# A change to a kernel

A Trainium2 kernel in raw Bass. Each change is traced through the code before it is run; then its result is given, and at the end why.

## The inputs

From the reference program:

~~~python
kernel_name = 'mk_adj_ffn_d1_adj_r2_1cf44f'
~~~

The reference program's inputs, by name, type and shape:

~~~text
x: float32 [32, 256, 128]
adj: float32 [256, 256]
L0_gnn_W_lin: float32 [128, 128]
L0_gnn_W_val: float32 [128, 128]
L0_gnn_a: float32 [4, 32]
L0_gnn_W_out: float32 [128, 128]
L0_gnn_src: int32 [256]
L0_gnn_dst: int32 [256]
L0_ffn_Wr: float32 [128, 8]
L0_ffn_br: float32 [8]
L0_ffn_W1: float32 [8, 128, 256]
L0_ffn_b1: float32 [8, 256]
L0_ffn_W2: float32 [8, 256, 128]
L0_ffn_b2: float32 [8, 128]
L0_ffn_gamma: float32 [128]
L0_ffn_beta: float32 [128]
~~~

## The kernel

This version passes the check below. Parts that the changes do not touch are left out, as marked.

~~~python
import concourse.bass as bass
from concourse import mybir
from contextlib import ExitStack
def gnn_moe_program(nc, x, adj, nets, a_row, router, w1, w2, edges_row, edges_col, br, biases, gamma, beta, out):
    f32 = mybir.dt.float32
    f32r = mybir.dt.float32r
    i32 = mybir.dt.int32
    u32 = mybir.dt.uint32
    ALU = mybir.AluOpType
    ACT = mybir.ActivationFunctionType
    AX = mybir.AxisListType
    ACTIVATION, VECTOR = mybir.EngineType.Activation, mybir.EngineType.DVE
    P = 128
    B, N, D = x.shape
    C = N // P
    E = edges_row.shape[1]
    K = E // P
    H = 4
    DH = D // H
    X = br.shape[0]
    F = w1.shape[1] // X
    FC = F // P
    EW = F
    assert EW == FC * D
    TOP = 2
    ROWS = B * H
    G = 2
    NP = B // G
    T = G * C
    CAPACITY = float(-(-B * N * 5 // 4 // X))
    SLOPE = 0.2
    LN_EPS = 1e-5
    LOG_EPS = 1e-8
    LOW = -1e30
    ctx = ExitStack()
    with ctx:
        def sb(name, shape, dt=f32):
            return ctx.enter_context(nc.sbuf_tensor(name, shape, dt))
        def sem(name):
            return ctx.enter_context(nc.semaphore(name))
# ... lines 41 to 52 left out
        a_sb = sb("a_sb", [P, D])
# ... lines 54 to 69 left out
        before = sb("before", [P, K * E])
# ... lines 71 to 93 left out
        z_lo = sb("z_lo", [P, 2 * T * D], f32r)
        gathered = sb("gathered", [P, 2 * G * 2 * E])
        q_low = sb("q_low", [P, 2 * G * E])
        act_q = sb("act_q", [P, 2 * G * E])
        av = sb("av", [P, 2 * G * K * D])
        target_hot, adj_pick = av[:, 0:K * N], av[:, K * N:2 * K * N]
        yT = sb("yT", [P, 2 * G * N])
        u = sb("u", [P, 2 * T * D])
        weighed = u
        logits_e = sb("logits_e", [P, K * ROWS])
        scan = sb("scan", [ROWS, E])
# ... lines 105 to 116 left out
        expertT = sb("expertT", [X, (TOP + 1) * B])
        weight_bc = sb("weight_bc", [P, B * 2 * TOP])
        offsets_i = sb("offsets_i", [P, B * TOP], i32)
        b1_sel = sb("b1_sel", [P, FC * TOP * B])
        b2_mix = sb("b2_mix", [P, B])
        w1_sel = sb("w1_sel", [P, 2 * G * TOP * 2 * EW], f32r)
        w2_sel = gathered
        hT = sb("hT", [P, 2 * G * TOP * FC * N])
        sT = yT
        w1_sb = hT
        uT_hi, uT_lo = z_hi, z_lo
        centred = q_low
        psum = ctx.enter_context(nc.psum_tensor("psum", [P, 8 * 512], f32))
        banks = [psum[:, n * 512:(n + 1) * 512] for n in range(8)]
        XCH = 8
        s_edges, s_nets, s_adj, s_route_in, s_w1_in, s_w2_in = (sem(n) for n in (
            "s_edges", "s_nets", "s_adj", "s_route_in", "s_w1_in", "s_w2_in"))
        s_x = [sem(f"s_x_in{n}") for n in range(XCH)]
        s_const, s_ident, s_prep, s_prep_pe, s_sorted, s_hots, s_adj_pe, s_adj_dve, s_log = (
            sem(n) for n in ("s_const", "s_ident", "s_prep", "s_prep_pe", "s_sorted", "s_hots",
                             "s_adj_pe", "s_adj_dve", "s_log"))
        s_same, s_mm, s_z_act, s_shift1, s_weighed, s_mult = (sem(n) for n in (
            "s_same", "s_mm", "s_z_act", "s_shift1", "s_weighed", "s_mult"))
        s_stats, s_mv, s_ve, s_rstd, s_z, s_zhi, s_zlo, s_G, s_gt, s_vp, s_vs, s_lr, s_e = (
            sem(n) for n in ("s_stats", "s_mv", "s_ve", "s_rstd", "s_z", "s_zhi", "s_zlo", "s_G", "s_gt",
                             "s_vp", "s_vs", "s_lr", "s_e"))
        s_sm, s_sm_pe, s_sm_act = sem("s_sm"), sem("s_sm_pe"), sem("s_sm_act")
        s_av, s_y, s_ys, s_o, s_x1, s_shift, s_u_dve, s_u_act, s_t, s_ut = (
            sem(n) for n in ("s_av", "s_y", "s_ys", "s_o", "s_x1", "s_shift", "s_u_dve", "s_u_act", "s_t", "s_ut"))
        s_rt, s_rt_pe, s_rt_act = sem("s_rt"), sem("s_rt_pe"), sem("s_rt_act")
        s_w1_hi, s_w1_lo, s_uhi, s_ulo, s_xb = (sem(n) for n in ("s_w1_hi", "s_w1_lo", "s_uhi", "s_ulo", "s_xb"))
        s_w1, s_w2, s_h, s_gelu, s_f, s_s, s_tr, s_c, s_res, s_out = (
            sem(n) for n in ("s_w1", "s_w2", "s_h", "s_gelu", "s_f", "s_s", "s_tr", "s_c", "s_res", "s_out"))
        block = ctx.enter_context(nc.Block())
        def live(n):
            return not isinstance(n, int) or 0 <= n < NP
        def turns(eng, lag, turn, first=0):
            head = max(lag + lag % 2, 2)
            for i in range(first, head):
                turn(i, i % 2)
            with eng.Fori(head // 2, NP // 2) as j:
                turn(2 * j, 0)
                turn(2 * j + 1, 1)
            for i in range(NP, NP + lag):
                turn(i, i % 2)
        def cut(t, b, width, at=0, n=None):
            return t[:, bass.ds(b * width + at, width if n is None else n)]
        def load_offsets(engine, first, graphs=G):
            _, values = nc.values_load_multi_w_load_instructions(
                offsets_i[0:1, bass.ds(first * TOP, graphs * TOP)], engines=[engine], min_val=0, max_val=(X - 1) * EW,
                skip_runtime_bounds_check_because="the offsets are clamped to the table where they are computed")
            return values
        W_LIN, W_VAL, W_OUT = (nets_sb[:, n * D:(n + 1) * D] for n in range(3))
        def layer_norm_scale(pool, n, s, done):
            var = cut(mean_var, s, 2 * T).rearrange("p (t k) -> p t k", k=2)[:, :, 1]
            nc.gpsimd.tensor_tensor(cut(var_eps, s, T), var, ln_eps[:, :], ALU.add).then_inc(s_ve, 1)
            pool.wait_ge(s_ve, done + n + 1)
            nc.gpsimd.tensor_tensor(cut(rstd, s, T), cut(var_eps, s, T), minus_half[:, :],
                                    ALU.pow).then_inc(s_rstd, 1)
        def layer_norm_shift(pool, n, s, done, shift_done):
            mean = cut(mean_var, s, 2 * T).rearrange("p (t k) -> p t k", k=2)[:, :, 0]
            nc.gpsimd.tensor_tensor(cut(minus_mean, s, T), mean, minus_one[:, :], ALU.mult).then_inc(s_mm, 1)
            layer_norm_scale(pool, n, s, done)
            pool.wait_ge(s_rstd, done + n + 1)
            nc.gpsimd.tensor_tensor(cut(shift, s, T), cut(minus_mean, s, T), cut(rstd, s, T),
                                    ALU.mult).then_inc(shift_done, 1)
        def statistics(src, s):
            for t in range(T):
                last = nc.vector.bn_stats(cut(stats, s, T * 6, t * 6, 6), src[:, t * D:(t + 1) * D])
            last.then_inc(s_stats, 1)
        def means(s):
            for t in range(T):
                last = nc.vector.bn_aggr(cut(mean_var, s, T * 2, t * 2, 2), cut(stats, s, T * 6, t * 6, 6))
            last.then_inc(s_mv, 1)
        def normed(dst, src, s, slots, done):
            for t in slots:
                last = nc.vector.tensor_scalar(dst[:, t * D:(t + 1) * D], src[:, t * D:(t + 1) * D],
                                               cut(mean_var, s, 2 * T, 2 * t, 1), cut(rstd, s, T, t, 1),
                                               ALU.subtract, ALU.mult)
            last.then_inc(done, 1)
        @block.sync
        def _(sp):
            step = B // XCH
            def load_x(n):
                sp.dma_start(x_sb[:, n * step * C * D:(n + 1) * step * C * D]
                             .rearrange("p (b k) -> p b k", b=step),
                             x[n * step:(n + 1) * step].rearrange("b (p c) d -> p b (c d)", p=P)
                             ).then_inc(s_x[n], 16)
# ... lines 205 to 207 left out
            sp.dma_start(nets_sb[:], nets).then_inc(s_nets, 16)
            sp.dma_start(a_sb[:], a_row.partition_broadcast(P)).then_inc(s_nets, 16)
            sp.dma_start(adj_sb[:].rearrange("p (c m) -> p c m", c=C),
                         adj.rearrange("(p c) m -> p c m", p=P)).then_inc(s_adj, 16)
# ... lines 212 to 219 left out
            sp.dma_start(w2_sb[:], w2).then_inc(s_w2_in, 16)
            with sp.Fori(0, NP) as n:
                sp.wait_ge(s_res, n + 1)
                sp.dma_start(out[bass.ds(n * G, G)].rearrange("b (p c) d -> p b (c d)", p=P),
                             cut(x_sb, n, T * D).rearrange("p (b k) -> p b k", b=G)).then_inc(s_out, 16)
            sp.wait_ge(s_out, 16 * NP)
        @block.gpsimd
        def _(pool):
            nc.gpsimd.iota(count_row[:], [[1, N]], base=0, channel_multiplier=0,
                           allow_small_or_imprecise_dtypes=True).then_inc(s_const, 1)
            nc.gpsimd.iota(edge_col[:], [[P, K]], base=0, channel_multiplier=1,
                           allow_small_or_imprecise_dtypes=True).then_inc(s_const, 1)
            nc.gpsimd.iota(node_col[:], [[1, C]], base=0, channel_multiplier=C,
                           allow_small_or_imprecise_dtypes=True).then_inc(s_const, 1)
            nc.gpsimd.iota(node_row[:].rearrange("p (c n) -> p c n", c=C), [[1, C], [C, P]], base=0,
                           channel_multiplier=0, allow_small_or_imprecise_dtypes=True).then_inc(s_const, 1)
            nc.gpsimd.memset(log_eps[:], LOG_EPS).then_inc(s_const, 1)
            nc.gpsimd.memset(same[:], 0.0).then_inc(s_const, 1)
            nc.gpsimd.memset(ones[:], 1.0).then_inc(s_const, 1)
            nc.gpsimd.memset(minus_half[:], -0.5).then_inc(s_const, 1)
            nc.gpsimd.memset(minus_one[:], -1.0).then_inc(s_const, 1)
            nc.gpsimd.memset(ln_eps[:], LN_EPS).then_inc(s_const, 1)
            nc.gpsimd.memset(ident[:], 0.0).then_inc(s_ident, 1)
            pool.wait_ge(s_ident, 1)
            nc.gpsimd.affine_select(out=ident[:], in_=ident[:], compare_op=ALU.not_equal, fill=1.0, base=0,
                                    pattern=[[-1, P]], channel_multiplier=1).then_inc(s_ident, 1)
            pool.wait_ge(s_const, 10)
            pool.wait_ge(s_nets, 32)
            def turn(i, r):
                if live(i - 1):
                    n, s = i - 1, (r + 1) % 2
                    pool.wait_ge(s_mv, n + 1)
                    layer_norm_shift(pool, n, s, 0, s_shift1)
                if live(i - 5):
                    n, s = i - 5, (r + 1) % 2
                    pool.wait_ge(s_lr, n + 1)
                    nc.gpsimd.tensor_tensor(
                        cut(weighed, s, G * K * D).rearrange("p (m d) -> p m d", d=D),
                        cut(act_q, s, G * K * D).rearrange("p (m d) -> p m d", d=D),
                        a_sb[:].unsqueeze(1).to_broadcast([P, G * K, D]), ALU.mult).then_inc(s_weighed, 1)
            turn(0, 0)
            turn(1, 1)
            pool.wait_ge(s_sorted, 2)
            turn(2, 0)
            for k in range(K):
                nc.gpsimd.tensor_scalar(cut(target_hot, k, N), count_row[:], sorted_col[:, 2 * k + 1:2 * k + 2],
                                        None, ALU.is_equal).then_inc(s_hots, 1)
            turn(3, 1)
            turns(pool, 5, turn, 4)
            pool.wait_ge(s_same, 1)
            nc.gpsimd.tensor_scalar(start_low[:], same[:, 0:E], -LOW, LOW, ALU.mult, ALU.add).then_inc(s_hots, 1)
            nc.gpsimd.tensor_scalar(is_last[:], same[:, 1:E + 1], -1.0, 1.0, ALU.mult,
                                    ALU.add).then_inc(s_hots, 1)
            for k in range(K):
                nc.gpsimd.tensor_scalar(cut(spread, k, N), node_row[:], sorted_col[:, 2 * k:2 * k + 1], None,
                                        ALU.is_equal).then_inc(s_hots, 1)
            pool.wait_ge(s_w1_hi, 1)
            nc.gpsimd.tensor_tensor(w1_parts[:, X * EW:2 * X * EW], w1_sb[:, 0:X * EW],
                                    w1_parts[:, 0:X * EW].bitcast(f32), ALU.subtract).then_inc(s_w1_lo, 1)
            def turn(n, s):
                pool.wait_ge(s_mv, NP + n + 1)
                if not isinstance(n, int) or n >= 2:
                    pool.wait_ge(s_u_act, n - 1)
                    pool.wait_ge(s_u_dve, n - 1)
                layer_norm_shift(pool, n, s, NP, s_shift)
            turns(pool, 0, turn)
            pool.wait_ge(s_route_in, 16 * 5)
            def turn(i, r):
                if live(i):
                    pool.wait_ge(s_uhi, i + 1)
                    nc.gpsimd.tensor_tensor(cut(uT_lo, r, G * N), cut(uT_sb, i, G * N),
                                            cut(uT_hi, r, G * N).bitcast(f32), ALU.subtract).then_inc(s_ulo, 1)
                if live(i - 4):
                    pool.wait_ge(s_mv, 2 * NP + i - 4 + 1)
                    layer_norm_scale(pool, i - 4, r, 2 * NP)
                if live(i):
                    pair = cut(x_sb, i, T * D).rearrange("p (t d) -> p t d", t=T)
                    nc.gpsimd.tensor_tensor(pair, pair, beta_sb[:].unsqueeze(1).to_broadcast([P, T, D]),
                                            ALU.add).then_inc(s_xb, 1)
            turns(pool, 4, turn)
        @block.scalar
        def _(act):
            nc.scalar.preload_act_table_set("natural_log_exp_and_others")
            act.wait_ge(s_prep_pe, 2)
            act.wait_ge(s_prep, PREP_GATHER)
            nc.scalar.copy(sorted_row[:], banks[6]).then_inc(s_sorted, 1)
            nc.scalar.copy(sorted_col[:], banks[7][:, 0:2 * K]).then_inc(s_sorted, 1)
            def turn(i, r):
                if live(i - 2):
                    n, s = i - 2, r
                    act.wait_ge(s_shift1, n + 1)
                    for t in range(C, T):
                        last = nc.scalar.activation(cut(z, s * T + t, D), cut(x_sb, n, T * D, t * D, D),
                                                    ACT.Identity, bias=cut(shift, s, T, t, 1),
                                                    scale=cut(rstd, s, T, t, 1))
                    last.then_inc(s_z_act, 1)
                    act.wait_ge(s_z_act, n + 1)
                    act.wait_ge(s_z, n + 1)
                    nc.scalar.copy(cut(z_hi, s, T * D), cut(z, s, T * D)).then_inc(s_zhi, 1)
                if live(i - 3):
                    n, s = i - 3, (r + 1) % 2
                    act.wait_ge(s_G, n + 1)
                    nc.scalar.copy(cut(gathered, s, G * 2 * E), psum[:, 2 * s * 512:(2 * s + G) * 512]
                                   ).then_inc(s_gt, 1)
                if live(i - 4):
                    n, s = i - 4, r
                    act.wait_ge(s_vp, n + 1)
                    nc.scalar.mul(cut(q_low, s, G * E), banks[4 + s], SLOPE)
                    nc.scalar.copy(cut(v_sb, n, G * K * D), banks[6 + s]).then_inc(s_vs, 1)
            turns(act, 4, turn)
            act.wait_ge(s_adj_dve, 2)
            nc.scalar.activation(log_adj[:], adj_edge[:], ACT.Ln, bias=log_eps[:]).then_inc(s_log, 1)
            act.wait_ge(s_sm, SM_SHIFTED)
            nc.scalar.activation(expo[:], shifted[:], ACT.Exp).then_inc(s_sm_act, 1)
            act.wait_ge(s_w1_in, 16)
            nc.scalar.copy(w1_parts[:, 0:X * EW], w1_sb[:, 0:X * EW]).then_inc(s_w1_hi, 1)
            def turn(i, r):
                if live(i - 2):
                    n, s = i - 2, r
                    act.wait_ge(s_y, n + 1)
                    nc.scalar.copy(cut(yT, s, G * N), banks[s]).then_inc(s_ys, 1)
                if live(i - 8):
                    n, s = i - 8, r
                    act.wait_ge(s_t, n + 1)
                    for g in range(G):
                        last = nc.scalar.activation(cut(uT_sb, n, G * N, g * N, N),
                                                    banks[4 + s][:, g * N:(g + 1) * N], ACT.Copy,
                                                    accum_out=cut(usum, n, G, g, 1))
                    last.then_inc(s_ut, 1)
                if live(i - 6):
                    n, s = i - 6, r
                    act.wait_ge(s_shift, n + 1)
                    if isinstance(i, int) and i >= NP:
                        act.wait_ge(s_t, n - 1)
                    for c in range(C):
                        t = C + c
                        last = nc.scalar.activation(cut(u, s * T + t, D), cut(x_sb, n, T * D, t * D, D),
                                                    ACT.Identity, bias=cut(shift, s, T, t, 1),
                                                    scale=cut(rstd, s, T, t, 1))
                    last.then_inc(s_u_act, 1)
            turns(act, 8, turn)
            for n, (at, src) in enumerate(((0, 1), (3, 7))):
                act.wait_ge(s_rt, (RT_MAX1, RT_MAX2)[n])
                nc.scalar.activation(route[:, (src + 2) * X:(src + 3) * X], route[:, src * X:(src + 1) * X],
                                     ACT.Exp, bias=small[:, at:at + 1],
                                     accum_out=small[:, at + 1:at + 2]).then_inc(s_rt_act, 1)
            act.wait_ge(s_rt, RT_DIFF)
            nc.scalar.activation(small[:, 8:9], small[:, 7:8], ACT.Exp).then_inc(s_rt_act, 1)
            nc.scalar.preload_act_table(ACT.Gelu)
            def split_u(n, s):
                nc.scalar.copy(cut(uT_hi, s, G * N), cut(uT_sb, n, G * N)).then_inc(s_uhi, 1)
            def choose_w1(s, g, offsets):
                for k in range(TOP):
                    chosen = w1_parts[:].rearrange("p (h e) -> p h e", h=2)[:, :, bass.ds(offsets[k], EW)]
                    last = nc.scalar.copy(cut(w1_sel, (s * G + g) * TOP + k, 2 * EW)
                                          .rearrange("p (h e) -> p h e", h=2), chosen)
                last.then_inc(s_w1, 1)
            for n in range(2):
                split_u(n, n)
            act.wait_ge(s_w1_lo, 1)
            act.wait_ge(s_rt, RT_OFFSETS)
            for m in range(G + 1):
                choose_w1(m // G, m % G, load_offsets(ACTIVATION, m, 1))
            act.wait_ge(s_rt, RT_B1)
            def turn(n, s):
                more = 2 if not isinstance(n, int) else min(NP - 1 - n, 2)
                if more:
                    offsets = load_offsets(ACTIVATION, n * G + G + 1, more)
                for g in range(G):
                    act.wait_ge(s_h, G * n + g + 1)
                    for k in range(TOP):
                        for c in range(FC):
                            last = nc.scalar.activation(
                                cut(hT, ((s * G + g) * TOP + k) * FC + c, N),
                                banks[2 * g + k][:, c * N:(c + 1) * N], ACT.Gelu,
                                bias=b1_sel[:, bass.ds(n * G + g + (c * TOP + k) * B, 1)])
                    last.then_inc(s_gelu, 1)
                    if g == 0 and more:
                        choose_w1((s + 1) % 2, 1, offsets[0:TOP])
                if more == 2:
                    choose_w1(s, 0, offsets[TOP:2 * TOP])
                    split_u(n + 2, s)
            for n in range(2):
                turn(n, n)
            with act.Fori(1, NP // 2 - 1) as j:
                turn(2 * j, 0)
                turn(2 * j + 1, 1)
            for n in range(NP - 2, NP):
                turn(n, n % 2)
        @block.vector
        def _(dve):
            prep = [0]
            def chain(ins, s, n, hold=True):
                n[0] += 1
                ins.then_inc(s, 1)
                if hold:
                    dve.wait_ge(s, n[0])
# ... lines 417 to 421 left out
            chain(nc.vector.scalar_tensor_tensor(out=key_row[:], in0=edges_row_i[:], scalar=float(E),
                                                 in1=count_row[:], op0=ALU.mult, op1=ALU.add),
                  s_prep, prep, False)
            chain(nc.vector.scalar_tensor_tensor(out=key_col[:], in0=edges_col_f[:, 0:K], scalar=float(E),
                                                 in1=edge_col[:], op0=ALU.mult, op1=ALU.add), s_prep, prep)
            for k in range(K):
                chain(nc.vector.tensor_scalar(cut(before, k, E), key_row[:], key_col[:, k:k + 1], None,
# ... lines 429 to 431 left out
            for k in range(K):
                for q in range(2):
                    chain(nc.vector.tensor_scalar(cut(placed, 2 * k + q, E), count_row[:], rank[:, k:k + 1],
                                                  edges_col_f[:, q * K + k:q * K + k + 1],
                                                  ALU.is_equal, ALU.mult), s_prep, prep, False)
            assert prep[0] == PREP_PLACED
            for k in range(K):
# ... lines 439 to 441 left out
            def turn(i, r):
                if isinstance(i, int) and i in (0, 2):
                    dve.wait_ge(s_x[i // 2], 16)
                if live(i - 1):
                    dve.wait_ge(s_stats, i)
                if live(i - 2):
                    n, s = i - 2, r
                    dve.wait_ge(s_rstd, n + 1)
                    normed(cut(z, s, T * D), cut(x_sb, n, T * D), s, range(C), s_z)
                if live(i - 1):
                    means((r + 1) % 2)
                if live(i):
                    statistics(cut(x_sb, i, T * D), r)
                if isinstance(i, int) and i == 2:
                    dve.wait_ge(s_sorted, 1)
                    for c in range(C):
                        chain(nc.vector.tensor_scalar(cut(source_of, c, E), cut(sorted_row, 0, E),
                                                      node_col[:, c:c + 1], None, ALU.is_equal),
                              s_prep, prep, False)
                    assert prep[0] == PREP_SOURCE
                if live(i - 2):
                    n, s = i - 2, r
                    dve.wait_ge(s_zhi, n + 1)
                    nc.vector.tensor_tensor(cut(z_lo, s, T * D), cut(z, s, T * D),
                                            cut(z_hi, s, T * D).bitcast(f32), ALU.subtract).then_inc(s_zlo, 1)
                if live(i - 5):
                    n, s = i - 5, (r + 1) % 2
                    dve.wait_ge(s_vs, n + 1)
                    nc.vector.tensor_tensor(cut(act_q, s, G * E), banks[4 + s], cut(q_low, s, G * E),
                                            ALU.max).then_inc(s_lr, 1)
                if live(i - 6):
                    n, s = i - 6, r
                    dve.wait_ge(s_weighed, n + 1)
                    nc.vector.tensor_reduce(cut(raw_logits, n, G * K * H),
                                            cut(weighed, s, G * K * D).rearrange("p (m d) -> p m d", d=DH),
                                            AX.X, ALU.add).then_inc(s_e, 1)
            for i in range(2):
                turn(i, i)
            dve.wait_ge(s_prep_pe, 1)
            for c in range(C):
                chain(nc.vector.tensor_scalar(cut(gather, 2 * c + 1, E), banks[6][:, E:2 * E],
                                              node_col[:, c:c + 1], None, ALU.is_equal),
                      s_prep, prep, c == C - 1)
            for c in range(C):
                chain(nc.vector.scalar_tensor_tensor(
                    out=cut(gather, 2 * c, E), in0=banks[6][:, 0:E], scalar=node_col[:, c:c + 1],
                    in1=cut(gather, 2 * c + 1, E).bitcast(f32), op0=ALU.is_equal, op1=ALU.add),
                    s_prep, prep, False)
            assert prep[0] == PREP_GATHER
            for i in range(2, 4):
                turn(i, i % 2)
            dve.wait_ge(s_hots, K)
            dve.wait_ge(s_adj_pe, 1)
            nc.vector.tensor_tensor(adj_pick, banks[5], target_hot, ALU.mult).then_inc(s_adj_dve, 1)
            dve.wait_ge(s_adj_dve, 1)
            nc.vector.tensor_reduce(adj_edge[:], adj_pick.rearrange("p (k m) -> p k m", k=K),
# ... lines 498 to 503 left out
            sm = [0]
            dve.wait_ge(s_e, NP)
            dve.wait_ge(s_log, 1)
            for k in range(K):
# ... lines 508 to 514 left out
            logits = banks[5][0:ROWS, 0:E]
            chain(nc.vector.tensor_tensor_scan(scan[:], start_low[0:ROWS], logits, LOW, ALU.add, ALU.max),
                  s_sm, sm)
            chain(nc.vector.tensor_tensor(at_last[:], scan[:], is_last[0:ROWS], ALU.mult), s_sm, sm)
            chain(nc.vector.tensor_tensor_scan(seg_max[:, ::-1], same[0:ROWS, E:0:-1], at_last[:, ::-1], 0.0,
                                               ALU.mult, ALU.add), s_sm, sm)
            chain(nc.vector.tensor_tensor(shifted[:], logits, seg_max[:], ALU.subtract), s_sm, sm, False)
            assert sm[0] == SM_SHIFTED
            dve.wait_ge(s_sm_act, 1)
            chain(nc.vector.tensor_tensor_scan(scan[:], same[0:ROWS, 0:E], expo[:], 0.0, ALU.mult, ALU.add),
                  s_sm, sm)
            chain(nc.vector.tensor_tensor(at_last[:], scan[:], is_last[0:ROWS], ALU.mult), s_sm, sm)
            chain(nc.vector.tensor_tensor_scan(seg_sum[:, ::-1], same[0:ROWS, E:0:-1], at_last[:, ::-1], 0.0,
                                               ALU.mult, ALU.add), s_sm, sm)
            chain(nc.vector.reciprocal(scan[:], seg_sum[:]), s_sm, sm)
            chain(nc.vector.tensor_tensor(attn[:], expo[:], scan[:], ALU.mult), s_sm, sm, False)
            assert sm[0] == SM_ATTN
            dve.wait_ge(s_sm_pe, 2)
            chain(nc.vector.tensor_copy(attn_e[:].rearrange("p (b k h) -> p b k h", b=B, k=K),
                                        banks[5][:, 0:K * ROWS].rearrange("p (k b h) -> p b k h", k=K, b=B)),
                  s_sm, sm)
            def scaled(n, s, i):
                dve.wait_ge(s_shift, n + 1)
                if isinstance(i, int) and i >= NP:
                    dve.wait_ge(s_t, n - 1)
                for t in range(C):
                    last = nc.vector.tensor_scalar(cut(u, s * T + t, D), cut(x_sb, n, T * D, t * D, D),
                                                   cut(rstd, s, T, t, 1), cut(shift, s, T, t, 1),
                                                   ALU.mult, ALU.add)
                last.then_inc(s_u_dve, 1)
            def turn(i, r):
                if live(i - 3):
                    n, s = i - 3, (r + 1) % 2
                    pair = cut(x_sb, n, T * D)
                    dve.wait_ge(s_o, n + 1)
                    nc.vector.tensor_tensor(pair, banks[2 + s], pair, ALU.add).then_inc(s_x1, 1)
                if live(i):
                    if isinstance(i, int) and i == 2:
                        dve.wait_ge(s_y, 1)
                    weights = attn_e[:].rearrange("p (b k h) -> p (b k) h", b=B, k=K)
                    weights = weights[:, bass.ds(i * G * K, G * K)].unsqueeze(3)
                    nc.vector.tensor_tensor(
                        cut(av, r, G * K * D).rearrange("p (k h d) -> p k h d", k=G * K, h=H),
                        cut(v_sb, i, G * K * D).rearrange("p (k h d) -> p k h d", k=G * K, h=H),
                        weights.to_broadcast([P, G * K, H, DH]), ALU.mult).then_inc(s_av, 1)
                if live(i - 3):
                    dve.wait_ge(s_x1, i - 3 + 1)
                if live(i - 4):
                    dve.wait_ge(s_stats, NP + i - 4 + 1)
                if live(i - 6):
                    scaled(i - 6, r, i)
                if live(i - 3):
                    statistics(cut(x_sb, i - 3, T * D), (r + 1) % 2)
                if live(i - 4):
                    means(r)
            turns(dve, 6, turn)
            rt = [0]
            def col(n):
                return route[:, n * X:(n + 1) * X]
            def softmax(at, out_at, src, n_act):
                chain(nc.vector.tensor_reduce(small[:, at:at + 1], src, AX.X, ALU.max, negate=True),
                      s_rt, rt, False)
                dve.wait_ge(s_rt_act, n_act)
                chain(nc.vector.reciprocal(small[:, at + 2:at + 3], small[:, at + 1:at + 2]), s_rt, rt)
                chain(nc.vector.tensor_scalar(col(out_at + 2), col(out_at + 1), small[:, at + 2:at + 3], None,
                                              ALU.mult), s_rt, rt)
            dve.wait_ge(s_route_in, 16 * 5)
            dve.wait_ge(s_rt_pe, 1)
            chain(nc.vector.scalar_tensor_tensor(out=col(1), in0=banks[6][0:B, 0:X], scalar=1.0 / N,
                                                 in1=br_sb[:], op0=ALU.mult, op1=ALU.add), s_rt, rt)
            softmax(0, 2, col(1), 1)
            assert rt[0] == RT_PROBS
            dve.wait_ge(s_rt_pe, 2)
            chain(nc.vector.reciprocal(col(6), banks[7][0:B, 0:X]), s_rt, rt)
            chain(nc.vector.tensor_scalar(col(6), col(6), CAPACITY / N, 1.0, ALU.mult, ALU.min), s_rt, rt)
            chain(nc.vector.tensor_tensor(col(7), col(4), col(6), ALU.mult), s_rt, rt)
            softmax(3, 8, col(7), 2)
            chain(nc.vector.max(col(11), col(10)), s_rt, rt)
# ... lines 593 to 597 left out
            chain(nc.vector.tensor_scalar(small[:, 12:12 + TOP], route[:, 12 * X:12 * X + TOP], float(EW),
                                          float((X - 1) * EW), ALU.mult, ALU.min), s_rt, rt, False)
            dve.wait_ge(s_rt_act, 3)
            chain(nc.vector.tensor_scalar(small[:, 9:10], small[:, 8:9], 1.0, None, ALU.add), s_rt, rt)
            chain(nc.vector.reciprocal(small[:, 10:11], small[:, 9:10]), s_rt, rt)
            chain(nc.vector.tensor_tensor(small[:, 11:12], small[:, 10:11], small[:, 8:9], ALU.mult), s_rt, rt)
            chain(nc.vector.tensor_tensor(
                spread_w[:].rearrange("p (b q) -> p b q", q=2 * TOP),
                ident[0:B, 0:B].unsqueeze(2).to_broadcast([B, B, 2 * TOP]),
                small[:, 10:10 + 2 * TOP].unsqueeze(1).to_broadcast([B, B, 2 * TOP]), ALU.mult),
                s_rt, rt, False)
            assert rt[0] == RT_SPREAD
# ... lines 610 to 632 left out
            def rows(i, r):
                if live(i - 3):
                    statistics(banks[6 + (r + 1) % 2], (r + 1) % 2)
                    dve.wait_ge(s_stats, 2 * NP + i - 3 + 1)
                if live(i - 4):
                    n, s = i - 4, r
                    dve.wait_ge(s_rstd, 2 * NP + n + 1)
                    dve.wait_ge(s_xb, n + 1)
                    if isinstance(n, int) and n == NP - 1:
                        dve.wait_ge(s_c, NP)
                    for t in range(T):
                        tile = cut(x_sb, n, T * D, t * D, D)
# ... lines 645 to 650 left out
                if live(i):
                    offsets = load_offsets(VECTOR, i * G)
                    for m in range(G * TOP):
                        g, k = m // TOP, m % TOP
                        last = nc.vector.tensor_scalar(
                            cut(w2_sel, r * G * TOP + m, FC * D), w2_sb[:, bass.ds(offsets[m], EW)],
                            cut(weight_bc, i, G * 2 * TOP, g * 2 * TOP + k, 1), None, ALU.mult)
                    last.then_inc(s_w2, 1)
                if live(i - 3):
                    n, s = i - 3, (r + 1) % 2
                    dve.wait_ge(s_mv, 2 * NP + n + 1)
                    for t in range(T):
                        last = nc.vector.scalar_tensor_tensor(
                            out=cut(centred, s * T + t, D), in0=banks[6 + s][:, t * D:(t + 1) * D],
                            scalar=cut(mean_var, s, 2 * T, 2 * t, 1), in1=gamma_sb[:],
                            op0=ALU.subtract, op1=ALU.mult)
                    last.then_inc(s_c, 1)
            def turn(i, r):
                after = isinstance(i, int) and i > NP
                if live(i - 3) and not after:
                    dve.wait_ge(s_tr, i - 3 + 1)
                drain = isinstance(i, int) and i == NP
                if drain:
                    rows(i, r)
                if live(i - 2):
                    n, s = i - 2, r
                    dve.wait_ge(s_f, n + 1)
                    for g in range(G):
                        last = nc.vector.scalar_tensor_tensor(
                            out=cut(sT, s * G + g, N), in0=banks[4 + s][:, g * N:(g + 1) * N],
                            scalar=cut(b2_mix, n, G, g, 1), in1=cut(uT_sb, n, G * N, g * N, N),
                            op0=ALU.add, op1=ALU.add)
                    last.then_inc(s_s, 1)
                if live(i - 3) and after:
                    dve.wait_ge(s_tr, i - 3 + 1)
                if not drain:
                    rows(i, r)
            turns(dve, 4, turn)
        @block.tensor
        def _(pe):
            def mm(out_, lhsT, rhs, start=True, stop=True):
                return nc.tensor.matmul(out_, lhsT, rhs, start=start, stop=stop)
            def stay_warm(n, spare):
                for _ in range(n):
                    mm(spare[:, 0:N], ones[:], count_row[:])
            pe.wait_ge(s_const, 10)
            stay_warm(4, banks[0])
            pe.wait_ge(s_prep, PREP_PLACED)
            for k in range(K):
                last = mm(banks[6], ones_r[:], cut(placed, k, 2 * E), k == 0, k == K - 1)
            last.then_inc(s_prep_pe, 1)
            pe.wait_ge(s_prep, PREP_PLACE)
            for j in range(K):
                for k in range(K):
                    last = mm(banks[7][:, 2 * j:2 * j + 2], cut(place, k, E, j * P, P),
                              edges_col_r[:].rearrange("p (q k) -> p k q", k=K)[:, k], k == 0, k == K - 1)
            last.then_inc(s_prep_pe, 1)
# ... lines 708 to 710 left out
            for k in range(K):
                for c in range(C):
                    last = mm(banks[5][:, k * N:(k + 1) * N], cut(source_of, c, E, k * P, P),
                              cut(adj_sb, c, N), c == 0, c == C - 1)
            last.then_inc(s_adj_pe, 1)
            pe.wait_ge(s_prep, PREP_GATHER)
            pe.wait_ge(s_nets, 32)
            def turn(i, r):
                if live(i - 2):
                    n, s = i - 2, r
                    pe.wait_ge(s_zlo, n + 1)
                    for g in range(G):
                        for c in range(C):
                            for part in (z_hi, z_lo):
                                last = mm(banks[2 * s + g], cut(part, s * T + g * C + c, D),
                                          cut(gather, c, 2 * E),
                                          c == 0 and part is z_hi, c == C - 1 and part is z_lo)
                    last.then_inc(s_G, 1)
                if live(i - 3):
                    n, s = i - 3, (r + 1) % 2
                    pe.wait_ge(s_gt, n + 1)
                    if not isinstance(n, int) or n >= 2:
                        pe.wait_ge(s_lr, n - 1)
                    for g in range(G):
                        for k in range(K):
                            mm(banks[4 + s][:, (g * K + k) * D:(g * K + k + 1) * D],
                               cut(gathered, s * G + g, 2 * E, k * P, P), W_LIN)
                    for g in range(G):
                        for k in range(K):
                            last = mm(banks[6 + s][:, (g * K + k) * D:(g * K + k + 1) * D],
                                      cut(gathered, s * G + g, 2 * E, E + k * P, P), W_VAL)
                    last.then_inc(s_vp, 1)
            for i in range(4):
                turn(i, i % 2)
            pe.wait_ge(s_adj_dve, 1)
            turns(pe, 3, turn, 4)
            pe.wait_ge(s_ident, 2)
            stay_warm(0, banks[3])
            pe.wait_ge(s_sm, SM_LOGITS)
            for k in range(K):
                last = nc.tensor.transpose(banks[5][0:ROWS, k * P:(k + 1) * P], cut(logits_e, k, ROWS), ident[:])
            last.then_inc(s_sm_pe, 1)
            stay_warm(11, banks[3])
            pe.wait_ge(s_sm, SM_ATTN)
            for k in range(K):
                last = nc.tensor.transpose(banks[5][:, k * ROWS:(k + 1) * ROWS], attn[:, k * P:(k + 1) * P],
                                           ident[0:ROWS, 0:ROWS])
            last.then_inc(s_sm_pe, 1)
            stay_warm(0, banks[3])
            pe.wait_ge(s_hots, 2 * K + 2)
            def turn(i, r):
                if isinstance(i, int) and i > NP + 1:
                    stay_warm(2, banks[0])
                if live(i - 7):
                    n, s = i - 7, (r + 1) % 2
                    pe.wait_ge(s_u_dve, n + 1)
                    pe.wait_ge(s_u_act, n + 1)
                    for t in range(T):
                        last = nc.tensor.transpose(banks[4 + s][:, t * P:(t + 1) * P],
                                                   cut(u, s * T + t, D), ident[:])
                    last.then_inc(s_t, 1)
                if live(i - 1):
                    n, s = i - 1, (r + 1) % 2
                    pe.wait_ge(s_av, n + 1)
                    for g in range(G):
                        for k in range(K):
                            last = mm(banks[s][:, g * N:(g + 1) * N], cut(av, (s * G + g) * K + k, D),
                                      cut(spread, k, N), k == 0, k == K - 1)
                    last.then_inc(s_y, 1)
                if live(i - 2):
                    n, s = i - 2, r
                    pe.wait_ge(s_ys, n + 1)
                    if isinstance(n, int) and n == NP - 1:
                        pe.wait_ge(s_x1, n - 1)
                    for t in range(T):
                        last = mm(banks[2 + s][:, t * D:(t + 1) * D], cut(yT, s * T + t, P), W_OUT)
                    last.then_inc(s_o, 1)
            turns(pe, 7, turn)
            pe.wait_ge(s_route_in, 16 * 5)
            pe.wait_ge(s_ut, NP)
            mm(banks[6][0:B, 0:X], usum[:], router_sb[:]).then_inc(s_rt_pe, 1)
            stay_warm(3, banks[0])
            pe.wait_ge(s_rt, RT_PROBS)
            mm(banks[7][0:B, 0:X], ones[0:B, 0:B], route[:, 4 * X:5 * X]).then_inc(s_rt_pe, 1)
            stay_warm(8, banks[0])
            pe.wait_ge(s_rt, RT_SPREAD)
            mm(banks[7][:, 0:B * 2 * TOP], ones[0:B, :], spread_w[:]).then_inc(s_rt_pe, 1)
            stay_warm(1, banks[0])
            pe.wait_ge(s_rt, RT_DENSE)
# ... lines 800 to 805 left out
            for c in range(FC):
                mm(banks[7][:, c * TOP * B:(c + 1) * TOP * B], biases_sb[:, c * P:(c + 1) * P], expertT[:, 0:TOP * B])
            mm(banks[7][:, FC * TOP * B:(FC * TOP + 1) * B], biases_sb[:, F:F + D],
               expertT[:, TOP * B:(TOP + 1) * B]).then_inc(s_rt_pe, 1)
            def turned_back(n, s):
                pe.wait_ge(s_s, n + 1)
                for t in range(T):
                    last = nc.tensor.transpose(banks[6 + s][:, t * P:(t + 1) * P], cut(sT, s * T + t, P), ident[:])
                last.then_inc(s_tr, 1)
            def turn(i, r):
                drain = isinstance(i, int) and i == NP
                for g in range(G):
                    if live(i):
                        n, s = i, r
                        pe.wait_ge(s_w1, G * n + g + 1)
                        if g == 0:
                            pe.wait_ge(s_ulo, n + 1)
                        if not isinstance(n, int) or n >= 1:
                            pe.wait_ge(s_gelu, G * (n - 1) + g + 1)
                        for k in range(TOP):
                            for c in range(FC):
                                m = (s * G + g) * TOP + k
                                for half, part in ((0, uT_hi), (0, uT_lo), (1, uT_hi)):
                                    last = mm(banks[2 * g + k][:, c * N:(c + 1) * N],
                                              cut(w1_sel, 2 * m + half, EW, c * P, P),
                                              cut(part, s * G + g, N),
                                              (half, part) == (0, uT_hi), half == 1)
                        last.then_inc(s_h, 1)
                    if live(i - 2) and g == 0 and not drain:
                        turned_back(i - 2, r)
                    if live(i - 1):
                        n, s = i - 1, (r + 1) % 2
                        if g == 0:
                            pe.wait_ge(s_w2, n + 1)
                        pe.wait_ge(s_gelu, G * n + g + 1)
                        for k in range(TOP):
                            for c in range(FC):
                                m = (s * G + g) * TOP + k
                                last = mm(banks[4 + s][:, g * N:(g + 1) * N], cut(w2_sel, m * FC + c, D),
                                          cut(hT, m * FC + c, N), k == 0 and c == 0,
                                          k == TOP - 1 and c == FC - 1)
                        if g == G - 1:
                            last.then_inc(s_f, 1)
                if drain:
                    turned_back(i - 2, r)
            turns(pe, 2, turn)
PREP_PLACED = 12
PREP_PLACE = 14
PREP_GATHER = 18
PREP_SOURCE = 20
SM_LOGITS = 2
SM_SHIFTED = 6
SM_ATTN = 11
RT_MAX1 = 2
RT_PROBS = 4
RT_MAX2 = 8
RT_DIFF = 12
RT_SPREAD = 19
RT_OFFSETS = 22
RT_DENSE = 25
RT_TURNED = 26
RT_B1 = 27
def kernel(**inputs):
# ... lines 869 to 873 left out
    P = 128
    W1, b1, W2 = get["L0_ffn_W1"], get["L0_ffn_b1"], get["L0_ffn_W2"]
    X, D, F = W1.shape
    src, dst = get["L0_gnn_src"], get["L0_gnn_dst"]
    K = src.shape[0] // P
# ... lines 879 to 895 left out
    for name, a in arrays.items():
        a = np.ascontiguousarray(a)
        given[f"in_{name}"] = a
        args.append(nc.dram_tensor(f"in_{name}", a.shape, mybir.dt.from_np(a.dtype), kind="ExternalInput").ap())
    args.append(nc.dram_tensor("out_y", get["x"].shape, mybir.dt.float32, kind="ExternalOutput").ap())
# ... lines 901 to 904 left out
~~~

## The check

Each version is built for the chip and then run in the instruction-level simulator with its race detector on. The run must end, and the outputs must be finite and agree with the reference within bounds. A version can fail by a data race, a semaphore race, a deadlock, NaN or inf, wrong values, a read of memory that it has not written, or a refusal by the build. The simulator fills memory that was never written with NaN and refuses most reads of bytes that still belong to an earlier tile. The race detector takes semaphore waits and drains, with what follows from them, as order. Queue order serves between TensorE's matmuls and transposes, except in the row-tile case below; on another engine it does not order a compute instruction's write after an earlier compute instruction's read, whatever the distance. It also counts as data races, when nothing orders them, two engines on one PSUM bank and 32-partition quadrant, reads included; two matmuls from different row tiles of one tiling mode into one bank and quadrant; and two Pool instructions in which different Q7 cores both read or both write the same 16 partitions, the cores being counted from each operand's start partition. A wait on an engine's compute instruction covers its earlier compute instructions. Most reads of SBUF or PSUM bytes last written under another tensor's name are refused, padding included.

## Change 1, to the kernel above

~~~diff
--- before.py
+++ after.py
@@ -135,6 +135,7 @@
         s_const, s_ident, s_prep, s_prep_pe, s_sorted, s_hots, s_adj_pe, s_adj_dve, s_log = (
             sem(n) for n in ("s_const", "s_ident", "s_prep", "s_prep_pe", "s_sorted", "s_hots",
                              "s_adj_pe", "s_adj_dve", "s_log"))
+        s_qp, s_ql = sem("s_qp"), sem("s_ql")
         s_same, s_mm, s_z_act, s_shift1, s_weighed, s_mult = (sem(n) for n in (
             "s_same", "s_mm", "s_z_act", "s_shift1", "s_weighed", "s_mult"))
         s_stats, s_mv, s_ve, s_rstd, s_z, s_zhi, s_zlo, s_G, s_gt, s_vp, s_vs, s_lr, s_e = (
@@ -180,6 +181,11 @@
             pool.wait_ge(s_rstd, done + n + 1)
             nc.gpsimd.tensor_tensor(cut(shift, s, T), cut(minus_mean, s, T), cut(rstd, s, T),
                                     ALU.mult).then_inc(shift_done, 1)
+        def times_a(engine, n, s):
+            engine.tensor_tensor(
+                cut(weighed, s, G * K * D).rearrange("p (m d) -> p m d", d=D),
+                cut(act_q, s, G * K * D).rearrange("p (m d) -> p m d", d=D),
+                a_sb[:].unsqueeze(1).to_broadcast([P, G * K, D]), ALU.mult).then_inc(s_weighed, 1)
         def statistics(src, s):
             for t in range(T):
                 last = nc.vector.bn_stats(cut(stats, s, T * 6, t * 6, 6), src[:, t * D:(t + 1) * D])
@@ -250,13 +256,10 @@
                     n, s = i - 1, (r + 1) % 2
                     pool.wait_ge(s_mv, n + 1)
                     layer_norm_shift(pool, n, s, 0, s_shift1)
-                if live(i - 5):
+                if live(i - 5) and not (isinstance(i, int) and i - 5 == NP - 1):
                     n, s = i - 5, (r + 1) % 2
                     pool.wait_ge(s_lr, n + 1)
-                    nc.gpsimd.tensor_tensor(
-                        cut(weighed, s, G * K * D).rearrange("p (m d) -> p m d", d=D),
-                        cut(act_q, s, G * K * D).rearrange("p (m d) -> p m d", d=D),
-                        a_sb[:].unsqueeze(1).to_broadcast([P, G * K, D]), ALU.mult).then_inc(s_weighed, 1)
+                    times_a(nc.gpsimd, n, s)
             turn(0, 0)
             turn(1, 1)
             pool.wait_ge(s_sorted, 2)
@@ -323,8 +326,9 @@
                                    ).then_inc(s_gt, 1)
                 if live(i - 4):
                     n, s = i - 4, r
+                    act.wait_ge(s_qp, n + 1)
+                    nc.scalar.mul(cut(q_low, s, G * E), banks[4 + s], SLOPE).then_inc(s_ql, 1)
                     act.wait_ge(s_vp, n + 1)
-                    nc.scalar.mul(cut(q_low, s, G * E), banks[4 + s], SLOPE)
                     nc.scalar.copy(cut(v_sb, n, G * K * D), banks[6 + s]).then_inc(s_vs, 1)
             turns(act, 4, turn)
             act.wait_ge(s_adj_dve, 2)
@@ -466,9 +470,12 @@
                                             cut(z_hi, s, T * D).bitcast(f32), ALU.subtract).then_inc(s_zlo, 1)
                 if live(i - 5):
                     n, s = i - 5, (r + 1) % 2
-                    dve.wait_ge(s_vs, n + 1)
+                    dve.wait_ge(s_ql, n + 1)
                     nc.vector.tensor_tensor(cut(act_q, s, G * E), banks[4 + s], cut(q_low, s, G * E),
                                             ALU.max).then_inc(s_lr, 1)
+                if isinstance(i, int) and i == NP + 4:
+                    dve.wait_ge(s_lr, NP)
+                    times_a(nc.vector, NP - 1, (NP - 1) % 2)
                 if live(i - 6):
                     n, s = i - 6, r
                     dve.wait_ge(s_weighed, n + 1)
@@ -533,6 +540,7 @@
             chain(nc.vector.tensor_copy(attn_e[:].rearrange("p (b k h) -> p b k h", b=B, k=K),
                                         banks[5][:, 0:K * ROWS].rearrange("p (k b h) -> p b k h", k=K, b=B)),
                   s_sm, sm)
+            dve.wait_ge(s_vs, NP)
             def scaled(n, s, i):
                 dve.wait_ge(s_shift, n + 1)
                 if isinstance(i, int) and i >= NP:
@@ -731,10 +739,12 @@
                     pe.wait_ge(s_gt, n + 1)
                     if not isinstance(n, int) or n >= 2:
                         pe.wait_ge(s_lr, n - 1)
+                        pe.wait_ge(s_vs, n - 1)
                     for g in range(G):
                         for k in range(K):
-                            mm(banks[4 + s][:, (g * K + k) * D:(g * K + k + 1) * D],
-                               cut(gathered, s * G + g, 2 * E, k * P, P), W_LIN)
+                            last = mm(banks[4 + s][:, (g * K + k) * D:(g * K + k + 1) * D],
+                                      cut(gathered, s * G + g, 2 * E, k * P, P), W_LIN)
+                    last.then_inc(s_qp, 1)
                     for g in range(G):
                         for k in range(K):
                             last = mm(banks[6 + s][:, (g * K + k) * D:(g * K + k + 1) * D],
~~~

### Trace

1. The hunks, in order.
- Two semaphores are added, `s_qp` and `s_ql`.
- `times_a(engine, n, s)` is factored out. It reads `act_q[s]` and `a_sb`, writes `weighed[s]` (alias of `u`) and increments `s_weighed`.
- Pool skips the product when `i - 5 == NP - 1`.
- ACT waits `s_qp` and writes `q_low` from `banks[4 + s]` with an `s_ql` increment. It then waits `s_vp` and copies `banks[6 + s]` to `v_sb`.
- DVE waits `s_ql` instead of `s_vs` before the max. At `i == NP + 4` it waits `s_lr >= NP` and runs `times_a(nc.vector, NP - 1, ...)`.
- DVE gains `dve.wait_ge(s_vs, NP)` after `attn_e`.
- PE gains `pe.wait_ge(s_vs, n - 1)`, and the last W_LIN matmul increments `s_qp`.

2. Is `s_qp` right for the ACT read of `banks[4 + s]`? PE issues G*K = 4 matmuls into that bank per turn, and the increment sits on the last. The Trainium skill's TensorE page says matmuls complete in program order, so `s_qp >= n + 1` covers all four. While ACT reads bank 4 or 5, PE writes bank 6 or 7. Those banks differ, so there is no collision.

3. Can PE overwrite bank 4 or 5 too early? For n = 2, s = 0, PE waits `s_lr >= 1`, the max of n = 0. That max itself waited `s_ql >= 1`, so the ACT read of n = 0 is covered too. For n = 3 the value is 2. In the dynamic loop the first trip is i = 4, n = 1, where the value is 0 and there is no earlier use of s = 1 by this stage. The adjacency use of bank 5 is closed by `pe.wait_ge(s_adj_dve, 1)`.

4. Can PE overwrite bank 6 or 7 too early? `s_lr` used to imply `s_vs`, and no longer does. The new `pe.wait_ge(s_vs, n - 1)` supplies it: n = 2 needs `s_vs >= 1`, the copy of n = 0. That gap is filled.

5. Is `q_low[s]` overwritten while DVE still reads it? ACT writes for n after `s_qp >= n + 1`. The producer of that increment comes behind PE's `s_lr >= n - 1`, which is the max of n - 2 on the same slot. Ordered.

6. Does DVE read `v_sb` safely later? The `av` products of the second phase read every pair, and `dve.wait_ge(s_vs, NP)` precedes them. ACT's copy of n = NP - 1 brings `s_vs` to NP. Satisfied, and no cycle: ACT needs only `s_vp`, which PE gives independently of this wait.

7. Operands of the DVE product: `act_q`, broadcast `a_sb` and `weighed` are all fp32 in SBUF starting at partition 0, a legal `tensor_tensor`. Does DVE see the `a_sb` load? Pool waits `s_nets >= 32` before its turns and DVE later waits `s_rstd` from Pool. That path orders it.

8. The DVE tail, with NP symbolic. `turns(dve, 6, turn)` is traced here as the loop that reaches i = NP .. NP+5 as integers; the hunk's integer test fires once, at NP+4. Turn NP+3 runs the max for n = NP-2 (`s_lr` = NP-1), then waits `s_weighed >= NP-2` and reduces n = NP-3. Turn NP+4 waits `s_ql >= NP`, runs the max for NP-1, waits `s_lr >= NP` and writes `weighed[(NP-1)%2]`. It then waits `s_weighed >= NP-1` and reduces n = NP-2. Turn NP+5 waits `s_weighed >= NP` and reduces NP-1.

9. Does the DVE write to `weighed` clash with an earlier reader? The last reader of that slot is the DVE reduce of NP-3, in turn NP+3. The `s_lr >= NP` wait is on a later DVE instruction and so covers that reduce. It also makes `act_q` visible. Pool's earlier write of that slot, for NP-3, was waited for with `s_weighed >= NP-2`. The slot itself is clean.

10. Is `act_q[(NP-1)%2]` free when the max of NP-1 writes it? Pool's read for NP-3 is behind `s_weighed >= NP-2` in turn NP+3. Free.

11. Now the count on `s_weighed`. Pool raises it for n = 0 .. NP-2, NP-1 increments in all, and DVE raises it once, for NP-1. When the DVE increment is issued in turn NP+4, what is known of Pool? Only `s_weighed >= NP-2`, meaning products 0 .. NP-3. Pool's product for NP-2 starts after `s_lr >= NP-1` and may still be running.

12. Does any other path order Pool's product NP-2 before the DVE increment? DVE's waits in between are `s_ql >= NP` and `s_lr >= NP`. `s_lr` is DVE's own. `s_ql` comes from ACT, which depends on PE's `s_qp`. PE depends on `s_gt`, `s_lr >= NP-2` and `s_vs >= NP-2`. ACT's dependence on Pool is `s_shift1 >= NP`, raised in Pool turn NP. Pool's in-order queue puts product NP-6 before that, while product NP-2 lies in Pool turn NP+3. The only wait on `s_weighed` is DVE's own. No path exists.

13. Consequence: `dve.wait_ge(s_weighed, n + 1)` with n = NP-2 asks for NP-1. It can be met by NP-1 Pool increments, or by NP-2 Pool increments plus DVE's own for NP-1. In the second case the reduce of NP-2 reads `weighed[(NP-2)%2]` while Pool writes it. Before the change only Pool raised this semaphore, so the value named one increment.

14. Would timing hide it in a run? Pool's product has a head start of a reduce, a max and the DVE product. It probably lands first, so the values are probably right. Timing is not order to the detector: the two increments come from different engines with nothing between them.

15. Remaining place: the skipped Pool turn. `pool.wait_ge(s_lr, NP)` disappears with it. Later ACT writes to `u` come after `s_shift`, which needs `s_mv` above NP, behind the DVE reduces and `times_a`. Still ordered, and no wait is starved: `s_weighed` does reach NP.

16. Weighing: no hang, no illegal operand and no unwritten read is found. The fault is the shared counter `s_weighed`, whose wait for NP-1 different increments can satisfy. The unordered read of `weighed` by the reduce follows from that wait, so the root and likeliest first report is the semaphore race. A data race on `weighed` is the alternative label. The forecast is that this version fails with a semaphore race.

Verdict before the run: it fails with a semaphore race (chance of passing: 4 in 100).

### Result

The version failed with a semaphore race.

~~~text
SemaphoreRace: DVE (I-1348) waits for semaphore $129 s_weighed >= 15, which can be met by Pool (I-202) (incremented it to 15) and also by DVE (I-1346) (incremented it to 16): on hardware the wait may pass after either.
~~~

## Trying a fix

Steps 11 to 13 found this fault. With `NP` = 16, the reduce's wait is `s_weighed >= 15`; Pool (I-202) is its product for `NP - 2`, and DVE (I-1346) is `times_a(nc.vector, ...)`. The DVE increment must come after Pool's fifteenth, so DVE should wait first.

~~~diff
--- before.py
+++ after.py
@@ -476,4 +476,5 @@
                 if isinstance(i, int) and i == NP + 4:
                     dve.wait_ge(s_lr, NP)
+                    dve.wait_ge(s_weighed, NP - 1)
                     times_a(nc.vector, NP - 1, (NP - 1) % 2)
                 if live(i - 6):
~~~

At the new wait Pool alone can have raised `s_weighed`, so 15 names its product for `NP - 2`. The DVE increment then follows as the sixteenth, and both reduces read finished data. Pool needs only `s_lr >= NP - 1` for that product, given in the turn before, so no cycle arises. The product for `NP - 1` stays on DVE, but no longer overlaps Pool's last one. A hidden fault behind the split of `s_vs` is the remaining risk. Chance of passing: 93 in 100.

The patched version passed the check.

The run confirms that ordering DVE's increment behind Pool's fifteenth clears the race, with no deadlock and no second fault in the simulator; the patched version was not run on a chip. The patch cures the fault. It gives up one overlap: the last DVE product now waits for Pool's product of `NP - 2`, which uses the other slot of `weighed`. Moving the DVE product below the reduce's own wait in that turn would supply the same order.

## Why change 1 failed

The deciding rule is the check's, and the message applies it: an increment that a wait does not count, but that can meet the wait in place of one that it counts, must be ordered after that wait or after the increments that the wait counts. Before the change Pool alone raised `s_weighed`, in queue order, so each value named one product.

On a chip the engines run independently and meet only at semaphores, as the Trainium skill's overview page states. An early pass would let the reduce read `weighed[0]` while Pool writes it. Pool's head start makes that unlikely, and whether it ever happens is not run.

The trace in hindsight. The forecast was right, and steps 11 to 13 decided it. Step 12's search for another path holds: Pool's product `NP - 2` lies in Pool turn 19, while ACT needs Pool only up to `s_shift1 >= NP`, raised in turn 16.

Step 8 rests on an assumption where it says "`turns(dve, 6, turn)` is traced here": the printed call of that form drives the later `scaled` turns, and the call for this phase is left out. Its turn contents still follow from the printed `turn`, and the message supports the order. The result settles the label left open in step 16. The pass of the patched version agrees with step 16 that no other fault is found.

To carry over. When one iteration of a product moves to another engine but keeps incrementing the old semaphore, check each wait for a smaller value: the new engine's increment must be ordered after that wait or after the increments that the wait counts, or have its own semaphore.
